# A change to a kernel

A Trainium2 kernel in raw Bass. Each change is traced through the code before it is run; then its result is given, and at the end why.

## The inputs

From the reference program:

~~~python
kernel_name = 'mk_gnn_resnorm_d2_gnn_r8_b892a2'
~~~

The reference program's inputs, by name, type and shape:

~~~text
x: float32 [12500, 32]
src: int32 [200000]
dst: int32 [200000]
edge_attr_3: float32 [200000, 3]
edge_attr_32: float32 [200000, 32]
edge_attr_4: float32 [200000, 4]
edge_weight: float32 [200000]
L0_gnn_W1: float32 [32, 64]
L0_gnn_b1: float32 [64]
L0_gnn_W2: float32 [64, 256]
L0_gnn_b2: float32 [256]
L0_gnn_si_w0: float32 [8, 8]
L0_gnn_si_w1: float32 [8, 8]
L1_gnn_w1: float32 [1, 64]
L1_gnn_b1: float32 [64]
L1_gnn_w2: float32 [64, 384]
L1_gnn_b2: float32 [384]
~~~

## The kernel

This version passes the check below. Parts that the changes do not touch are left out, as marked.

~~~python
from contextlib import ExitStack
from math import pi, sqrt
import numpy as np
import concourse.bass as bass
from concourse import mybir
F32, BF16, I32 = mybir.dt.float32, mybir.dt.bfloat16, mybir.dt.int32
ALU = mybir.AluOpType
ACT = mybir.ActivationFunctionType
AX_X = mybir.AxisListType.X
P = 128
N_NODES, N_EDGES = 12500, 200000
MUL, FEAT = 8, 32
HID = 64
TILES = 16
CHUNK = TILES * P
RING = 2
CHUNKS = -(-N_EDGES // (CHUNK * RING)) * RING
ROUNDS = CHUNKS // RING
EDGES = CHUNKS * CHUNK
SETS = 4
SET = CHUNK // SETS
# ... lines 22 to 30 left out
MM = MUL * MUL
W_PATHS, PATHS = (4, 7), (6, 7)
# ... lines 33 to 41 stand in the diff
ALPHA, C110, SI_SCALE = 0.25, 1.0 / sqrt(3.0), 1.0 / sqrt(MUL)
# ... lines 43 to 48 left out
K_11_0 = NORM1 * Y0 / sqrt(3.0)
K_11_1 = NORM1 * Y1 / sqrt(6.0)
K_11_2 = NORM1 * sqrt(3.0 / (8 * pi))
class Steps:
    def __init__(self, eng, sem, base=0):
        self.eng, self.sem, self.base, self.n = eng, sem, base, 0
    def done(self, instruction):
        instruction.then_inc(self.sem, 1)
        self.n += 1
# ... lines 58 to 64 stand in the diff
    frame_dram = nc.dram_tensor("frames", [P, CHUNKS * TILES * GEO[1]], F32).ap()
    off_dram = nc.dram_tensor("window_offsets", [N_GROUPS], I32).ap()
    rem_dram = nc.dram_tensor("window_remainders", [N_GROUPS], F32).ap()
    with ExitStack() as ctx:
        def sb(name, shape, dt=F32):
            return ctx.enter_context(nc.sbuf_tensor(name, shape, dt))
        def psum(name, shape, dt=F32):
            return ctx.enter_context(nc.psum_tensor(name, shape, dt))
        def sem(name):
            return ctx.enter_context(nc.semaphore(name))
        def slots(make):
            return [make(z) for z in range(RING)]
# ... lines 77 to 79 left out
        offs0 = sb("offs0", [1, GROUPS + N_GROUPS], I32)
# ... lines 81 to 88 stand in the diff
        eps = sb("eps", [P, 1])
# ... lines 90 to 94 left out
        dst_i = sb("dst_i", [P, 4 * GROUP], I32)
# ... lines 96 to 102 stand in the diff
        span_max = sb("span_max", [P, 2])
# ... lines 104 to 108 left out
        rem_i = sb("rem_i", [P, 4], I32)
# ... lines 110 to 118 stand in the diff
        last_part = slots(lambda z: sb(f"last_part{z}", [P, TILES, FEAT], BF16))
        q_sb = slots(lambda z: sb(f"q{z}", [P, TILES * PATHS[1] * MUL]))
        split = slots(lambda z: sb(f"split{z}", [P, GROUPS, 2 * FEAT]))
# ... lines 122 to 135 stand in the diff
        frames_stored = [sem(f"frames_stored{b}") for b in range(2)]
        windows_known = sem("windows_known")
        spans_reduced = sem("spans_reduced")
# ... lines 139 to 145 stand in the diff
        lengths_ready = sem("lengths_ready")
        frames_ready = sem("frames_ready")
        w2_scaled = sem("w2_scaled")
        var_ready = sem("var_ready")
# ... lines 150 to 157 left out
        class LayerSemaphores:
            def __init__(self, n):
                self.per_chunk = []
                def ring(name, count=1):
                    made = slots(lambda z: sem(f"l{n}_{name}{z}"))
                    self.per_chunk += [(semaphore, count) for semaphore in made]
# ... lines 164 to 170 stand in the diff
                self.rows_copied = ring("rows_copied")
                self.q_completed = ring("q_completed")
                self.geo_used = ring("geo_used")
                self.hidden_summed = ring("hidden_summed", 2)
# ... lines 175 to 182 stand in the diff
                self.onehot_ready = ring("onehot_ready")
                self.scattered = ring("scattered")
                self.windows_split = ring("windows_split")
                self.dve_body = sem(f"l{n}_dve_body")
                self.dve_prologue = sem(f"l{n}_dve_prologue")
# ... lines 188 to 202 stand in the diff
            return eng.value_load(passes_i[0:1, 0:1], min_val=1, max_val=PASSES_ALL)
# ... lines 204 to 208 left out
        def _(sp):
            sp.dma_start(dst_i[0:N_GROUPS // 4, :], dst_rows).then_inc(loaded["dst_rows"], 16)
            sp.dma_start(w1_sb[:], w1_0).then_inc(loaded["weights"], 16)
            sp.dma_start(b1_sb[:, 0:1], b1_0).then_inc(loaded["weights"], 16)
# ... lines 213 to 219 stand in the diff
            sp.dma_start(table[:, 0:BLOCKS, :], x_nodes).then_inc(loaded["nodes"], 16)
            sp.dma_start(dst_t[:], dst).then_inc(loaded["dst"], 16)
            for s in layers:
                for semaphore, count in s.per_chunk:
                    sp.sem_inc(semaphore, count)
            sp.dma_start(rel_sb[:], rel).then_inc(loaded["rel"], 16)
            def stream(n, count):
                s = layers[n]
                with sp.Fori(0, count) as j:
                    with sp.Fori(0, ROUNDS) as i:
# ... lines 230 to 234 left out
                        for z in range(RING):
                            k = i * RING + z
                            if n == 0:
                                sp.wait_ge(s.hidden_summed[z], r * 2)
                                sp.dma_start(mlp_sb[z][:, 0:SET], feat[bass.ds(k, 1)].rearrange("k p c -> p (k c)")
# ... lines 240 to 248 stand in the diff
            sp.dma_start(x1.rearrange("(b p) f -> p b f", p=P), table[:, 0:BLOCKS, :]).then_inc(x1_stored, 16)
            stream(1, count)
            sp.wait_ge(nodes_ready, 2)
            whole = N_NODES // P
# ... lines 253 to 257 left out
        def _(pool):
            nc.gpsimd.iota(iota[:], pattern=[[1, P]], base=0, channel_multiplier=0,
# ... lines 260 to 270 stand in the diff
            def gather(n, z, r):
                s = layers[n]
                pool.wait_ge(s.rows_read[z], r)
# ... lines 274 to 304 left out
        def _(act):
# ... lines 306 to 314 left out
            def store_frames():
# ... lines 316 to 318 left out
                for part in range(FRAME_PARTS):
                    cols = PART_TILES * GEO[1]
                    act.wait_ge(frames_ready, part + 1)
                    act.dma_start(frame_dram[:, part * cols:(part + 1) * cols],
# ... lines 323 to 343 stand in the diff
                if n == 0:
# ... lines 345 to 361 left out
            def complete_q(z, r):
                s = layers[1]
                q = q_sb[z][:].rearrange("p (t a i) -> p t a i", t=TILES, i=MUL)
                act.wait_ge(s.rows_read[z], r + 1)
                nc.scalar.activation(q[:, :, 1, :], q[:, :, 3, :], ACT.Copy).then_inc(s.q_completed[z], 1)
# ... lines 367 to 378 left out
            def one_hots(n, z, steps):
                s = layers[n]
                for half in range(2):
                    steps.need(steps.n - 1 + half)
# ... lines 383 to 403 stand in the diff
                s = layers[n]
                def body(i, z, r, last, steps):
                    k = i * RING + z
                    z1, r1 = next_chunk(z, r)
                    tail = last and z == RING - 1
# ... lines 409 to 413 left out
                    if not last:
# ... lines 415 to 440 stand in the diff
                    steps = Steps(act, s.act_steps, (r0 - 1) * (RING * 3))
# ... lines 442 to 452 left out
                    for half in range(2):
                        distances(n, 0, r0, half, steps)
# ... lines 455 to 461 stand in the diff
                        r = round_of(act, j, i)
# ... lines 463 to 487 left out
        def _(pe):
# ... lines 489 to 496 left out
            def sum_hidden(n, z, r, half):
# ... lines 498 to 501 left out
                else:
                    pe.wait_ge(s.hidden_ready[z], r * 2 + 1)
                nc.tensor.matmul(hps[:], w1_sb[:, half, :], mlp_sb[z][:, 0:SET], start=True, stop=True
                                 ).then_inc(s.hidden_summed[z], 1)
# ... lines 506 to 512 stand in the diff
                    if q >= 2:
                        pe.wait_ge(s.weights_used[z], r * H + (q - 1))
                    elif first:
# ... lines 516 to 548 stand in the diff
            def loop(n, count):
                H = HALVES[n]
                def body(z, r, last):
                    z1, r1 = next_chunk(z, r)
                    if last and z == RING - 1:
                        scatter(n, z, r)
# ... lines 555 to 572 stand in the diff
                with pe.Fori(0, count) as j:
                    r0 = round_of(pe, j, 0)
# ... lines 575 to 578 left out
                    if n == 0:
# ... lines 580 to 586 stand in the diff
                        for z in range(RING):
                            body(z, r, False)
                    r = round_of(pe, j, ROUNDS - 1)
                    for z in range(RING):
# ... lines 591 to 600 stand in the diff
            st = Steps(dve, setup_steps)
            def chain(instruction):
                st.need(st.done(instruction))
# ... lines 604 to 625 left out
            chain(nc.vector.tensor_single_scalar(rem_i[:], start_i[:], P - 1, ALU.bitwise_and))
# ... lines 627 to 646 stand in the diff
# ... lines 647 to 724 left out
            def q_a(z):
                return q_sb[z][:, 0:TILES * 3 * MUL].rearrange("p (t a i) -> p t a i", t=TILES, a=3)
            def q_b(z):
                return q_sb[z][:, TILES * 3 * MUL:TILES * 6 * MUL].rearrange("p (t m i) -> p t m i", t=TILES, m=3)
            def q_all(z):
                return q_sb[z][:].rearrange("p (t a i) -> p t a i", t=TILES, i=MUL)
            def harmonics(z):
# ... lines 732 to 774 stand in the diff
                nc.vector.tensor_tensor(rest[z][:], msg[z][:], upper(msg[z][:]), ALU.subtract).then_inc(s.rest_ready[z], 1)
            def cut_rest(n, z, r):
                s = layers[n]
                dve.wait_ge(s.rest_ready[z], r + 1)
                nc.vector.tensor_tensor(last_part[z][:], rest[z][:], upper(rest[z][:]), ALU.subtract
                                        ).then_inc(s.parts_ready[z], 1)
# ... lines 781 to 795 left out
            def project_sum(n, z):
                s = layers[n]
                if n == 0:
                    ins = nc.vector.tensor_reduce(
                        q_a(z)[:, :, 1, :], t_a[:, 0:TILES * 3 * MUL].rearrange("p (t i m) -> p t i m", t=TILES, m=3),
                        AX_X, ALU.add)
                else:
                    ins = nc.vector.tensor_reduce(
                        q_sb[z][:].rearrange("p (t c) -> p t c", t=TILES)[:, :, 3 * MUL:6 * MUL],
                        t_a[:].rearrange("p (t c m) -> p t c m", t=TILES, m=3), AX_X, ALU.add)
                ins.then_inc(s.rows_read[z], 1)
# ... lines 807 to 816 left out
            def add_window(g, cols, z, st):
                if g:
                    st.need(add_window.last)
                window = flat[:, bass.ds(cols[g], 2 * FEAT)]
                add_window.last = st.done(nc.vector.tensor_tensor(window, window, split[z][:, g, :], ALU.add))
            def load_columns(k):
                _, cols = nc.values_load_multi_w_load_instructions(
                    offs[0:1, bass.ds(k * GROUPS, GROUPS)], engines=(mybir.EngineType.DVE,), min_val=0,
                    max_val=(BLOCKS - 1) * FEAT)
                return cols
            def body0(i, z, r, st, tail):
# ... lines 828 to 903 stand in the diff
# ... lines 904 to 908 left out
                if not tail:
                    multiply(1, z1, r1, 3)
                    multiply(1, z1, r1, 4)
# ... lines 912 to 942 stand in the diff
                    project_sum(1, z)
# ... lines 944 to 951 stand in the diff
# ... lines 952 to 1022 left out
def kernel(x, src, dst, edge_attr_3, edge_attr_32, edge_attr_4, edge_weight, L0_gnn_W1, L0_gnn_b1, L0_gnn_W2,
# ... lines 1024 to 1026 left out
    def padded(a, n, value):
        a = np.asarray(a)
        return np.concatenate([a, np.full((n - a.shape[0], *a.shape[1:]), value, a.dtype)])
    def by_partition(a):
        return np.swapaxes(a.reshape(CHUNKS, TILES, P, *a.shape[1:]), 1, 2)
    def all_by_partition(a):
        return np.swapaxes(by_partition(a), 0, 1).reshape(P, CHUNKS * TILES, *a.shape[1:])
# ... lines 1034 to 1040 stand in the diff
    b1_0 = np.asarray(L0_gnn_b1).reshape(HID, 1)
    S = np.zeros((4, FEAT, 4, FEAT), np.float32)
    for b in range(4):
        S[b, :MUL, b, :MUL] = np.asarray(L0_gnn_si_w0)
        for m in range(3):
# ... lines 1046 to 1055 stand in the diff
    R00, R01, R10 = uv, MM + uv, 2 * MM + uv
    R0, R1, R2 = (3 * MM + uv * 3 + l for l in range(3))
    arrays = {
# ... lines 1059 to 1063 left out
        "dst_rows": dst_p.reshape(N_GROUPS // 4, 4 * GROUP),
# ... lines 1065 to 1078 stand in the diff
    args, ins = {}, {}
    for name, a in arrays.items():
        ins[f"in_{name}"] = np.ascontiguousarray(a)
        args[name] = nc.dram_tensor(f"in_{name}", a.shape, mybir.dt.from_np(a.dtype), kind="ExternalInput").ap()
# ... lines 1083 to 1086 left out
~~~

## The check

Each version is built for the chip and then run in the instruction-level simulator with its race detector on. The run must end, and the outputs must be finite and agree with the reference within bounds. A version can fail by a data race, a semaphore race, a deadlock, NaN or inf, wrong values, a read of memory that it has not written, or a refusal by the build. The simulator fills memory that was never written with NaN and refuses most reads of bytes that still belong to an earlier tile. The race detector takes semaphore waits and drains, with what follows from them, as order. Queue order serves between TensorE's matmuls and transposes, except in the row-tile case below; on another engine it does not order a compute instruction's write after an earlier compute instruction's read, whatever the distance. It also counts as data races, when nothing orders them, two engines on one PSUM bank and 32-partition quadrant, reads included; two matmuls from different row tiles of one tiling mode into one bank and quadrant; and two Pool instructions in which different Q7 cores both read or both write the same 16 partitions, the cores being counted from each operand's start partition. A wait on an engine's compute instruction covers its earlier compute instructions. Most reads of SBUF or PSUM bytes last written under another tensor's name are refused, padding included.

## Change 1, to the kernel above

~~~diff
--- before.py
+++ after.py
@@ -33,9 +33,11 @@
 HALF_TILES = (4, 2)
 HALVES = tuple(TILES // h for h in HALF_TILES)
 PLAN = TILES + 2 * GROUPS
-PE_TILES = ((0, 8), (0, 9))
-PE_HALVES = tuple(-(-PE_TILES[n][1] // HALF_TILES[n]) for n in range(2))
-DVE_SUMS = (((8, 12), (12, 16)), ((9, 12), (12, 16)))
+PE_SUMS = (((0, 8), (8, 12)), ((0, 6), (6, 12)))
+PE_TILES = 12
+DVE_TILES = TILES - PE_TILES
+BANKS = 2
+MLP_LOADS = (1, 2)
 GEO = (4, 9)
 FRAME_PARTS = 4
 PART_TILES = CHUNKS * TILES // FRAME_PARTS
@@ -58,7 +60,7 @@
         return self.n
     def need(self, n):
         self.eng.wait_ge(self.sem, self.base + n)
-BODY_STEPS, PROLOGUE_STEPS, TAIL_STEPS = (9, 10), (6, 7), (10, 12)
+BODY_STEPS, PROLOGUE_STEPS, TAIL_STEPS = (8, 9), (5, 6), (10, 12)
 def build(nc, x, x_nodes, x_self, src, dst, dst_rows, sh, feat, rel, dist, identity, w1_0, b1_0, w2_0, si, w1_1, b1_1,
           w2_1, out):
     x1 = nc.dram_tensor("x1_rows", [BLOCKS * P, FEAT], F32).ap()
@@ -81,8 +83,12 @@
         offs = sb("offs", [1, GROUPS + N_GROUPS], I32)
         w1_sb = sb("w1_sb", [P, 2, P])
         b1_sb = sb("b1_sb", [P, 2])
-        w1c_sb = sb("w1c_sb", [HID, 1])
-        w2_sb = [sb(f"w2_sb{n}", [P, W_PATHS[n], MM]) for n in range(2)]
+        w1c_sb = sb("w1c_sb", [P, 1])
+        w2_sb = [sb(f"w2_sb{n}", [P, 2, W_PATHS[n], MM]) for n in range(2)]
+        w2_oi = [sb(f"w2_oi{n}", [P, W_PATHS[n] * MM]) for n in range(2)]
+        bias_parts = [sb(f"bias_parts{n}", [P, 2, W_PATHS[n] * MM], BF16) for n in range(2)]
+        part_rows = sb("part_rows", [P, 3])
+        ones = sb("ones", [P, P], BF16)
         ident = sb("ident", [P, P])
         iota = sb("iota", [P, P])
         iota_p = sb("iota_p", [P, 1])
@@ -96,7 +102,7 @@
         dst_t = sb("dst_t", [P, CHUNKS * TILES], I32)
         rem_sb = sb("rem_sb", [P, N_GROUPS])
         si_sb = sb("si_sb", [P, P])
-        w2_tmp = sb("w2_tmp", [P, MM])
+        w2_tmp = sb("w2_tmp", [P, 2, MM])
         lowest = sb("lowest", [P, 4])
         highest = sb("highest", [P, 4])
         span = sb("span", [P, 4])
@@ -110,9 +116,9 @@
         rem_f = sb("rem_f", [P, 4])
         src_sb = slots(lambda z: sb(f"src{z}", [P, TILES], I32))
         geo_sb = slots(lambda z: sb(f"geo{z}", [P, TILES * max(GEO)]))
-        mlp_sb = slots(lambda z: sb(f"mlp{z}", [P, CHUNK]))
+        mlp_sb = slots(lambda z: sb(f"mlp{z}", [P, CHUNK // 2]))
         rows = slots(lambda z: sb(f"rows{z}", [P, TILES, FEAT]))
-        hidden = sb("hidden", [P, RING, CHUNK])
+        hidden = sb("hidden", [P, RING, CHUNK // 2])
         plan_sb = slots(lambda z: sb(f"slot_plan{z}", [P, PLAN]))
         gap = sb("gap", [P, TILES, P], BF16)
         onehot = slots(lambda z: sb(f"onehot{z}", [P, TILES, P], BF16))
@@ -122,14 +128,14 @@
         msg = slots(lambda z: sb(f"msg{z}", [P, TILES, FEAT]))
         rest = slots(lambda z: sb(f"rest{z}", [P, TILES, FEAT]))
         prod = sb("prod", [P, TILES * PATHS[1] * MM])
-        sums = sb("sums", [P, TILES * PATHS[1] * MUL])
+        sums = slots(lambda z: sb(f"sums{z}", [P, TILES * PATHS[1] * MUL]))
         t_a = sb("t_a", [P, TILES * 9 * MUL])
         t_b = sb("t_b", [P, TILES * 9 * MUL])
         xs = prod[:, 0:SELF_CHUNKS * P].rearrange("p (s c) -> p s c", c=P)
         wps = psum("wps", [P, 4 * 512])
         hps = psum("hps", [P, SET])
-        acc = slots(lambda z: psum(f"acc{z}", [P, 512]))
-        red = psum("red", [P, 512])
+        acc = psum("acc", [P, 512])
+        red = psum("red", [P, BANKS * 512])
         loaded = {n: sem(f"{n}_loaded") for n in
                   ("dst_rows", "dst", "rel", "nodes", "self", "weights", "l1_weights", "rem", "offs")}
         windows_stored = sem("windows_stored")
@@ -139,7 +145,6 @@
         spans_known = sem("spans_known")
         consts_ready = sem("consts_ready")
         iota_ready = sem("iota_ready")
-        hidden_filled = sem("hidden_filled")
         self_ready = sem("self_ready")
         self_added = sem("self_added")
         lengths_squared = sem("lengths_squared")
@@ -164,7 +169,7 @@
                     return made
                 self.src_loaded = ring("src_loaded", 16)
                 self.geo_loaded = ring("geo_loaded", 16)
-                self.mlp_loaded = ring("mlp_loaded", 16)
+                self.mlp_loaded = ring("mlp_loaded", 16 * MLP_LOADS[n])
                 self.rows_gathered = slots(lambda z: sem(f"l{n}_rows_gathered{z}"))
                 self.counts_reset = sem(f"l{n}_counts_reset")
                 self.rows_read = ring("rows_read")
@@ -175,8 +180,8 @@
                 self.hidden_ready = ring("hidden_ready", 2)
                 self.weights_ready = ring("weights_ready", HALVES[n])
                 self.weights_used = ring("weights_used", HALVES[n])
-                self.products_summed = ring("products_summed")
-                self.sums_copied = ring("sums_copied")
+                self.products_summed = ring("products_summed", BANKS)
+                self.sums_copied = ring("sums_copied", BANKS)
                 self.messages_ready = ring("messages_ready")
                 self.rest_ready = ring("rest_ready")
                 self.parts_ready = ring("parts_ready")
@@ -188,15 +193,19 @@
                 self.dve_tail = sem(f"l{n}_dve_tail")
                 self.act_steps = sem(f"l{n}_act_steps")
         layers = [LayerSemaphores(0), LayerSemaphores(1)]
+        def upper_row(ap):
+            return ap.bitcast(BF16)[:, 1::2]
         def upper(ap):
             return ap.bitcast(BF16)[:, :, 1::2]
         def products(n):
-            if n == 0:
-                return prod[:, 0:TILES * 6 * MM].rearrange("p (i h t c) -> p i h t c", i=MUL, h=2, t=TILES)
-            return prod[:].rearrange("p (i h t c) -> p i h t c", i=MUL, h=1, t=TILES)
-        def sums_by_half(n):
-            h = 2 - n
-            return sums[:, 0:TILES * PATHS[n] * MUL].rearrange("p (h t c) -> p h t c", h=h, t=TILES)
+            return prod[:, 0:PE_TILES * PATHS[n] * MM].rearrange("p (i h t c) -> p i h t c", i=MUL, h=2 - n, t=PE_TILES)
+        def products_oi(n):
+            return prod[:, PE_TILES * PATHS[n] * MM:TILES * PATHS[n] * MM].rearrange(
+                "p (h t c i) -> p h t c i", i=MUL, h=2 - n, t=DVE_TILES)
+        def summed_by_dve(n, q):
+            return q * HALF_TILES[n] >= PE_TILES
+        def sums_by_half(n, z):
+            return sums[z][:, 0:TILES * PATHS[n] * MUL].rearrange("p (h t c) -> p h t c", h=2 - n, t=TILES)
         block = ctx.enter_context(nc.Block())
         def passes(eng):
             eng.wait_ge(windows_known, 1)
@@ -213,7 +222,7 @@
             sp.dma_start(w2_sb[0][:], w2_0).then_inc(loaded["weights"], 16)
             sp.dma_start(ident[:], identity).then_inc(loaded["weights"], 16)
             sp.dma_start(w1c_sb[:], w1_1).then_inc(loaded["l1_weights"], 16)
-            sp.dma_start(b1_sb[0:HID, 1:2], b1_1).then_inc(loaded["l1_weights"], 16)
+            sp.dma_start(b1_sb[:, 1:2], b1_1).then_inc(loaded["l1_weights"], 16)
             sp.dma_start(w2_sb[1][:], w2_1).then_inc(loaded["l1_weights"], 16)
             sp.dma_start(xs, x_self).then_inc(loaded["self"], 16)
             sp.dma_start(si_sb[:], si).then_inc(loaded["self"], 16)
@@ -240,9 +249,10 @@
                                              ).then_inc(s.mlp_loaded[z], 16)
                             else:
                                 sp.wait_ge(s.hidden_ready[z], r * 2)
-                                sp.dma_start(mlp_sb[z][0:HID, :],
-                                             dist[bass.ds(k, 1), :].broadcast_to([HID, CHUNK])
-                                             ).then_inc(s.mlp_loaded[z], 16)
+                                for a in range(2):
+                                    sp.dma_start(mlp_sb[z][a * HID:(a + 1) * HID, :],
+                                                 dist[bass.ds(k, 1), a, :].broadcast_to([HID, CHUNK // 2])
+                                                 ).then_inc(s.mlp_loaded[z], 16)
             count = passes(sp)
             stream(0, count)
             sp.wait_ge(nodes_ready, 1)
@@ -260,11 +270,6 @@
                            allow_small_or_imprecise_dtypes=True)
             nc.gpsimd.iota(iota_p[:], pattern=[[0, 1]], base=0, channel_multiplier=1,
                            allow_small_or_imprecise_dtypes=True).then_inc(iota_ready, 1)
-            pool.wait_ge(iota_ready, 1)
-            nc.gpsimd.memset(hidden[HID:P, :, :], 0.0).then_inc(hidden_filled, 1)
-            pool.wait_ge(hidden_filled, 1)
-            nc.gpsimd.memset(hidden[HID:HID + 1, :, :], 1.0).then_inc(hidden_filled, 1)
-            pool.wait_ge(hidden_filled, 2)
             pool.wait_ge(spans_reduced, 1)
             nc.gpsimd.partition_all_reduce(span_max[:, 1:2], span_max[:, 0:1], P,
                                            bass.bass_isa.ReduceOp.max).then_inc(spans_known, 1)
@@ -323,21 +328,18 @@
                                   prod[:, part % 2 * cols:part % 2 * cols + cols]).then_inc(frames_stored[part % 2], 16)
             def hide(n, z, r, half):
                 s = layers[n]
-                c0 = half * 2 * SET
                 if half == 0:
                     act.wait_ge(s.weights_ready[z], r * HALVES[n])
                 if n == 0:
                     act.wait_ge(s.hidden_summed[z], r * 2 + half + 1)
-                    nc.scalar.activation(hidden[0:HID, z, c0:c0 + SET], hps[0:HID, :], ACT.Relu,
-                                         bias=b1_sb[0:HID, 0:1])
-                    nc.scalar.activation(hidden[0:HID, z, c0 + SET:c0 + 2 * SET], hps[HID:P, :], ACT.Relu,
-                                         bias=b1_sb[HID:P, 0:1]).then_inc(s.hidden_ready[z], 1)
+                    nc.scalar.activation(hidden[:, z, half * SET:(half + 1) * SET], hps[:], ACT.Relu,
+                                         bias=b1_sb[:, 0:1]).then_inc(s.hidden_ready[z], 1)
                 else:
                     if half == 0:
-                        act.wait_ge(s.mlp_loaded[z], r * 16 + 16)
-                    nc.scalar.activation(hidden[0:HID, z, c0:c0 + 2 * SET], mlp_sb[z][0:HID, c0:c0 + 2 * SET],
-                                         ACT.Relu, bias=b1_sb[0:HID, 1:2], scale=w1c_sb[:, 0:1]
-                                         ).then_inc(s.hidden_ready[z], 1)
+                        act.wait_ge(s.mlp_loaded[z], r * 32 + 32)
+                    nc.scalar.activation(hidden[:, z, half * SET:(half + 1) * SET],
+                                         mlp_sb[z][:, half * SET:(half + 1) * SET], ACT.Relu,
+                                         bias=b1_sb[:, 1:2], scale=w1c_sb[:, 0:1]).then_inc(s.hidden_ready[z], 1)
             def load_geo(n, k, z, r):
                 s = layers[n]
                 act.wait_ge(s.geo_used[z], r)
@@ -383,21 +385,21 @@
                     t0, t1 = half * TILES // 2, (half + 1) * TILES // 2
                     ins = nc.scalar.activation(onehot[z][:, t0:t1, :], gap[:, t0:t1, :], ACT.Relu, scale=-1.0, bias=1.0)
                 ins.then_inc(s.onehot_ready[z], 1)
-            def copy_sums(n, z, r):
-                s = layers[n]
-                a, b = PE_TILES[n]
+            def copy_sums(n, z, r, bank):
+                s = layers[n]
+                a, b = PE_SUMS[n][bank]
                 cols = (b - a) * PATHS[n] * MUL
-                act.wait_ge(s.products_summed[z], r + 1)
-                nc.scalar.activation(sums_by_half(n)[:, :, a:b, :],
-                                     red[:, 0:cols].rearrange("p (h t c) -> p h t c", h=2 - n, t=b - a), ACT.Copy
-                                     ).then_inc(s.sums_copied[z], 1)
+                act.wait_ge(s.products_summed[z], r * BANKS + bank + 1)
+                nc.scalar.activation(sums_by_half(n, z)[:, :, a:b, :],
+                                     red[:, bank * 512:bank * 512 + cols].rearrange("p (h t c) -> p h t c", h=2 - n, t=b - a),
+                                     ACT.Copy).then_inc(s.sums_copied[z], 1)
             def split_windows(n, z, r):
                 s = layers[n]
                 act.wait_ge(s.scattered[z], r + 1)
                 for g in range(GROUPS):
                     for w in range(2):
                         ins = nc.scalar.activation(split[z][:, g, w * FEAT:(w + 1) * FEAT],
-                                                   acc[z][:, g * FEAT:(g + 1) * FEAT], ACT.Identity,
+                                                   acc[:, g * FEAT:(g + 1) * FEAT], ACT.Identity,
                                                    scale=plan_sb[z][:, TILES + g * 2 + w:TILES + g * 2 + w + 1])
                 ins.then_inc(s.windows_split[z], 1)
             def loop(n, count):
@@ -415,26 +417,28 @@
                         load_geo(n, k + RING, z, r + 1)
                     if not tail:
                         distances(n, z1, r1, 1, steps)
-                        if n == 0:
+                    if n == 0:
+                        if not tail:
                             one_hots(n, z1, steps)
-                    if not last:
-                        hide(n, z, r + 1, 0)
-                        if n == 1:
+                            copy_sums(n, z1, r1, 0)
+                            copy_sums(n, z1, r1, 1)
+                        if not last:
+                            hide(n, z, r + 1, 0)
                             hide(n, z, r + 1, 1)
-                    if n == 1:
+                        split_windows(n, z, r)
+                    else:
+                        if not last:
+                            hide(n, z, r + 1, 0)
+                            hide(n, z, r + 1, 1)
                         if not tail:
+                            copy_sums(n, z1, r1, 0)
                             one_hots(n, z1, steps)
                         if not last:
                             copy_rows(n, i + 1, z, r + 1)
-                    if n == 0:
-                        split_windows(n, z, r)
+                        if not tail:
+                            copy_sums(n, z1, r1, 1)
                         if not last:
-                            hide(n, z, r + 1, 1)
-                    if n == 1 and not last:
-                        complete_q(z, r + 1)
-                    if not tail:
-                        copy_sums(n, z1, r1)
-                    if n == 1:
+                            complete_q(z, r + 1)
                         split_windows(n, z, r)
                 with act.Fori(0, count) as j:
                     r0 = round_of(act, j, 0)
@@ -455,7 +459,8 @@
                     one_hots(n, 0, steps)
                     if n == 1:
                         copy_rows(n, 0, 1, r0)
-                    copy_sums(n, 0, r0)
+                    for bank in range(BANKS):
+                        copy_sums(n, 0, r0, bank)
                     if n == 1:
                         complete_q(1, r0)
                     with act.Fori(0, ROUNDS - 1) as i:
@@ -506,7 +511,6 @@
             def weigh(n, z, r, halves, first=False):
                 s = layers[n]
                 H, T = HALVES[n], HALF_TILES[n]
-                w2 = w2_sb[n][:].rearrange("p a c -> p (a c)")
                 for q in halves:
                     if q == 0 or q == H // 2:
                         pe.wait_ge(s.hidden_ready[z], r * 2 + (1 if q == 0 else 2))
@@ -516,33 +520,42 @@
                         pe.wait_ge(s.weights_used[1 - z], r * H)
                     else:
                         pe.wait_ge(s.weights_used[1 - z], (r + z) * H + (q - 1))
-                    for t in range(T):
-                        col = (q % 2) * 1024 + t * (1024 // T)
-                        e0 = (q * T + t) * P
-                        ins = nc.tensor.matmul(wps[:, col:col + W_PATHS[n] * MM], hidden[:, z, e0:e0 + P], w2,
-                                               start=True, stop=True)
+                    oi = int(summed_by_dve(n, q))
+                    w2 = w2_oi[n][:] if oi else w2_sb[n][:, 0].rearrange("p a c -> p (a c)")
+                    C, B = W_PATHS[n] * MM, T // 2
+                    base = (q % 2) * 1024
+                    for a in range(2):
+                        nc.tensor.matmul(wps[:, base + a * 512:base + a * 512 + B * C], ones[a * HID:(a + 1) * HID, :],
+                                         bias_parts[n][a * HID:(a + 1) * HID, oi:oi + 1, :].broadcast_to([HID, B, C]),
+                                         start=True, stop=False)
+                    for b in range(B):
+                        e0 = (q * B + b) * P
+                        for a in range(2):
+                            col = base + a * 512 + b * C
+                            ins = nc.tensor.matmul(wps[:, col:col + C], hidden[a * HID:(a + 1) * HID, z, e0:e0 + P],
+                                                   w2[a * HID:(a + 1) * HID, :], start=False, stop=(b == B - 1))
                     ins.then_inc(s.weights_ready[z], 1)
-            def sum_products(n, z, r):
-                s = layers[n]
-                a, b = PE_TILES[n]
+            def sum_products(n, z, r, bank):
+                s = layers[n]
+                a, b = PE_SUMS[n][bank]
                 cols = (b - a) * PATHS[n] * MUL
                 pr = products(n)
-                pe.wait_ge(s.weights_used[z], r * HALVES[n] + PE_HALVES[n])
-                pe.wait_ge(s.sums_copied[1 - z], r + z)
+                pe.wait_ge(s.weights_used[z], r * HALVES[n] + -(-b // HALF_TILES[n]))
+                pe.wait_ge(s.sums_copied[1 - z], (r + z) * BANKS - (BANKS - 1 - bank))
                 for i in range(MUL):
-                    ins = nc.tensor.matmul(red[:, 0:cols], ident[:], pr[:, i, :, a:b, :], start=(i == 0),
-                                           stop=(i == MUL - 1))
+                    ins = nc.tensor.matmul(red[:, bank * 512:bank * 512 + cols], ident[:], pr[:, i, :, a:b, :],
+                                           start=(i == 0), stop=(i == MUL - 1))
                 ins.then_inc(s.products_summed[z], 1)
             def scatter(n, z, r):
                 s = layers[n]
                 pe.wait_ge(s.onehot_ready[z], r + 1)
                 pe.wait_ge(s.parts_ready[z], r + 1)
-                pe.wait_ge(s.windows_split[z], r)
+                pe.wait_ge(s.windows_split[1 - z], r + z)
                 cut = (upper(msg[z][:]), upper(rest[z][:]), last_part[z][:])
                 for t in range(TILES):
                     g, tg = divmod(t, GROUP_TILES)
                     for part in range(3):
-                        ins = nc.tensor.matmul(acc[z][:, g * FEAT:(g + 1) * FEAT], onehot[z][:, t, :],
+                        ins = nc.tensor.matmul(acc[:, g * FEAT:(g + 1) * FEAT], onehot[z][:, t, :],
                                                cut[part][:, t, :], start=(tg == 0 and part == 0),
                                                stop=(tg == GROUP_TILES - 1 and part == 2))
                 ins.then_inc(s.scattered[z], 1)
@@ -555,18 +568,19 @@
                         return
                     if n == 0:
                         weigh(n, z1, r1, range(2, H))
+                        sum_products(n, z1, r1, 0)
+                        sum_products(n, z1, r1, 1)
                         if not last:
                             sum_hidden(n, z, r + 1, 0)
                         scatter(n, z, r)
                         if not last:
                             sum_hidden(n, z, r + 1, 1)
-                        sum_products(n, z1, r1)
-                        if not last:
                             weigh(n, z, r + 1, (0, 1))
                     else:
-                        weigh(n, z1, r1, range(2, H - 2))
-                        sum_products(n, z1, r1)
-                        weigh(n, z1, r1, range(H - 2, H))
+                        weigh(n, z1, r1, range(2, 5))
+                        sum_products(n, z1, r1, 0)
+                        weigh(n, z1, r1, range(5, H))
+                        sum_products(n, z1, r1, 1)
                         if not last:
                             weigh(n, z, r + 1, (0, 1))
                         scatter(n, z, r)
@@ -580,7 +594,8 @@
                         for half in range(2):
                             sum_hidden(n, 1, r0, half)
                     weigh(n, 0, r0, range(2, H))
-                    sum_products(n, 0, r0)
+                    for bank in range(BANKS):
+                        sum_products(n, 0, r0, bank)
                     weigh(n, 1, r0, (0, 1))
                     with pe.Fori(0, ROUNDS - 1) as i:
                         r = round_of(pe, j, i)
@@ -591,10 +606,10 @@
                         body(z, r, True)
             pe.wait_ge(loaded["weights"], 64)
             pe.wait_ge(consts_ready, 1)
+            count = passes(pe)
             pe.wait_ge(w2_scaled, 1)
-            pe.wait_ge(hidden_filled, 2)
-            count = passes(pe)
             loop(0, count)
+            pe.wait_ge(w2_scaled, 2)
             loop(1, count)
         @block.vector
         def _(dve):
@@ -627,20 +642,39 @@
             chain(nc.vector.tensor_copy(rem_f[:], rem_i[:]))
             dve.nop().then_inc(windows_known, 1)
             dve.wait_ge(loaded["weights"], 64)
+            def split_bias(n):
+                C = W_PATHS[n] * MM
+                whole = w2_sb[n][:, 1].rearrange("p a c -> p (a c)")
+                middle, low, kept = t_a[:, 0:C], t_b[:, 0:C], sums[0][:, 0:C]
+                st.done(nc.vector.tensor_copy(w2_oi[n][:].rearrange("p (a o i) -> p a o i", o=MUL, i=MUL),
+                                              w2_sb[n][:, 0].rearrange("p a (i o) -> p a o i", o=MUL)))
+                st.done(nc.vector.tensor_scalar(kept, upper_row(whole), part_rows[:, 0:1], None, ALU.mult))
+                chain(nc.vector.tensor_tensor(middle, whole, upper_row(whole), ALU.subtract))
+                st.done(nc.vector.tensor_tensor(low, middle, upper_row(middle), ALU.subtract))
+                chain(nc.vector.scalar_tensor_tensor(out=kept, in0=upper_row(middle), scalar=part_rows[:, 1:2], in1=kept,
+                                                     op0=ALU.mult, op1=ALU.add))
+                chain(nc.vector.scalar_tensor_tensor(out=bias_parts[n][:, 0, :], in0=low, scalar=part_rows[:, 2:3],
+                                                     in1=kept, op0=ALU.mult, op1=ALU.add))
+                chain(nc.vector.tensor_copy(bias_parts[n][:, 1, :].rearrange("p (a o i) -> p a o i", o=MUL, i=MUL),
+                                            bias_parts[n][:, 0, :].rearrange("p (a i o) -> p a o i", i=MUL, o=MUL)))
+                dve.nop().then_inc(w2_scaled, 1)
+            st.done(nc.vector.memset(ones[:], 1.0))
+            st.done(nc.vector.tensor_tensor(part_rows[:], ident[:, 0:3], ident[:, HID:HID + 3], ALU.add))
             chain(nc.vector.tensor_scalar(w2_sb[0][:], w2_sb[0][:], ALPHA, None, ALU.mult))
-            st.done(nc.vector.tensor_scalar(w2_sb[0][:, 1, :], w2_sb[0][:, 1, :], C110, None, ALU.mult))
+            chain(nc.vector.tensor_scalar(w2_sb[0][:, :, 1, :], w2_sb[0][:, :, 1, :], C110, None, ALU.mult))
+            split_bias(0)
             dve.wait_ge(loaded["l1_weights"], 48)
             w2 = w2_sb[1]
             for path, factor in ((3, K_11_2), (0, K_00), (1, K_01), (2, K_10), (6, K_11_1)):
-                st.done(nc.vector.tensor_scalar(w2[:, path, :], w2[:, path, :], factor, None, ALU.mult))
+                st.done(nc.vector.tensor_scalar(w2[:, :, path, :], w2[:, :, path, :], factor, None, ALU.mult))
             st.need(st.n)
-            chain(nc.vector.tensor_scalar(w2_tmp[:], w2[:, 3, :], -1.0 / 3.0, None, ALU.mult))
-            chain(nc.vector.scalar_tensor_tensor(out=w2[:, 4, :], in0=w2[:, 4, :], scalar=K_11_0, in1=w2_tmp[:],
+            chain(nc.vector.tensor_scalar(w2_tmp[:], w2[:, :, 3, :], -1.0 / 3.0, None, ALU.mult))
+            chain(nc.vector.scalar_tensor_tensor(out=w2[:, :, 4, :], in0=w2[:, :, 4, :], scalar=K_11_0, in1=w2_tmp[:],
                                                  op0=ALU.mult, op1=ALU.add))
-            st.done(nc.vector.tensor_tensor(w2[:, 3, :], w2[:, 3, :], w2[:, 4, :], ALU.add))
-            chain(nc.vector.tensor_tensor(w2[:, 5, :], w2[:, 4, :], w2[:, 6, :], ALU.add))
-            chain(nc.vector.tensor_tensor(w2[:, 4, :], w2[:, 4, :], w2[:, 6, :], ALU.subtract))
-            dve.nop().then_inc(w2_scaled, 1)
+            st.done(nc.vector.tensor_tensor(w2[:, :, 3, :], w2[:, :, 3, :], w2[:, :, 4, :], ALU.add))
+            chain(nc.vector.tensor_tensor(w2[:, :, 5, :], w2[:, :, 4, :], w2[:, :, 6, :], ALU.add))
+            chain(nc.vector.tensor_tensor(w2[:, :, 4, :], w2[:, :, 4, :], w2[:, :, 6, :], ALU.subtract))
+            split_bias(1)
             dve.wait_ge(loaded["nodes"], 16)
             st.done(nc.vector.memset(table[:, BLOCKS, :], 0.0))
             for r in range(-(-SELF_CHUNKS // 4)):
@@ -732,43 +766,44 @@
                 return geo_sb[z][:, 0:TILES * GEO[0]].rearrange("p (t c) -> p t c", c=GEO[0])
             def frames(z):
                 return geo_sb[z][:].rearrange("p (t f m) -> p t f m", t=TILES, m=3)
-            def sums_of(n, half=0):
-                return sums_by_half(n)[:, half].rearrange("p t (a o) -> p t a o", o=MUL)
+            def sums_of(n, z, half=0):
+                return sums_by_half(n, z)[:, half].rearrange("p t (a o) -> p t a o", o=MUL)
             def multiply(n, z, r, q):
                 s = layers[n]
                 T = HALF_TILES[n]
                 t0 = q * T
-                C = PATHS[n] * MM
                 w = wps[:, (q % 2) * 1024:(q % 2) * 1024 + 1024].rearrange("p (t c) -> p t c", t=T)
-                pr = products(n)
                 dve.wait_ge(s.weights_ready[z], r * HALVES[n] + q + 1)
+                oi = summed_by_dve(n, q)
+                if oi:
+                    d0 = t0 - PE_TILES
+                    out = [products_oi(n)[:, h, d0:d0 + T].rearrange("p t (a o) i -> p t a o i", o=MUL)
+                           for h in range(2 - n)]
+                else:
+                    out = [products(n)[:, :, h, t0:t0 + T, :].rearrange("p i t (a o) -> p t a i o", o=MUL)
+                           for h in range(2 - n)]
                 if n == 0:
                     nc.vector.tensor_tensor(
-                        pr[:, :, 1, t0:t0 + T, :].rearrange("p i t (m o) -> p t m i o", m=3),
-                        w[:, :, 3 * MM:4 * MM].rearrange("p t (i o) -> p t i o", o=MUL).unsqueeze(2)
+                        out[1], w[:, :, 3 * MM:4 * MM].rearrange("p t (i o) -> p t i o", o=MUL).unsqueeze(2)
                         .broadcast_to([P, T, 3, MUL, MUL]),
-                        q_b(z)[:, t0:t0 + T].unsqueeze(4).broadcast_to([P, T, 3, MUL, MUL]), ALU.mult)
+                        q_b(z)[:, t0:t0 + T].unsqueeze(3 if oi else 4).broadcast_to([P, T, 3, MUL, MUL]), ALU.mult)
                     if q == 0:
+                        dve.wait_ge(s.rows_read[z], r + 1)
                         dve.wait_ge(s.rows_copied[z], r + 1)
                     ins = nc.vector.tensor_tensor(
-                        pr[:, :, 0, t0:t0 + T, :].rearrange("p i t (a o) -> p t a i o", a=3),
-                        w[:, :, 0:3 * MM].rearrange("p t (a i o) -> p t a i o", a=3, o=MUL),
-                        q_a(z)[:, t0:t0 + T].unsqueeze(4).broadcast_to([P, T, 3, MUL, MUL]), ALU.mult)
+                        out[0], w[:, :, 0:3 * MM].rearrange("p t (a i o) -> p t a i o", a=3, o=MUL),
+                        q_a(z)[:, t0:t0 + T].unsqueeze(3 if oi else 4).broadcast_to([P, T, 3, MUL, MUL]), ALU.mult)
                 else:
                     if q == 0:
                         dve.wait_ge(s.q_completed[z], r + 1)
                     ins = nc.vector.tensor_tensor(
-                        pr[:, :, 0, t0:t0 + T, :].rearrange("p i t (a o) -> p t a i o", a=7),
-                        w[:, :, 0:C].rearrange("p t (a i o) -> p t a i o", a=7, o=MUL),
-                        q_all(z)[:, t0:t0 + T].unsqueeze(4).broadcast_to([P, T, 7, MUL, MUL]), ALU.mult)
+                        out[0], w[:, :, 0:PATHS[1] * MM].rearrange("p t (a i o) -> p t a i o", a=7, o=MUL),
+                        q_all(z)[:, t0:t0 + T].unsqueeze(3 if oi else 4).broadcast_to([P, T, 7, MUL, MUL]), ALU.mult)
                 ins.then_inc(s.weights_used[z], 1)
-            def sum_tiles(n, z, r, which, st):
-                s = layers[n]
-                t0, t1 = DVE_SUMS[n][which]
-                dve.wait_ge(s.weights_used[z], r * HALVES[n] + -(-t1 // HALF_TILES[n]))
-                st.done(nc.vector.tensor_reduce(
-                    sums_by_half(n)[:, :, t0:t1, :], products(n)[:, :, :, t0:t1, :].rearrange("p i h t c -> p h t c i"),
-                    AX_X, ALU.add))
+            def sum_tiles(n, z, r, st):
+                s = layers[n]
+                dve.wait_ge(s.weights_used[z], r * HALVES[n] + HALVES[n])
+                st.done(nc.vector.tensor_reduce(sums_by_half(n, z)[:, :, PE_TILES:TILES, :], products_oi(n), AX_X, ALU.add))
             def cut_message(n, z, r):
                 s = layers[n]
                 dve.wait_ge(s.messages_ready[z], r + 1)
@@ -828,76 +863,71 @@
                 s = layers[0]
                 k = i * RING + z
                 z1, r1 = next_chunk(z, r)
-                sm, sm_v = sums_of(0, 0), sums_of(0, 1)
+                sm, sm_v = sums_of(0, z, 0), sums_of(0, z, 1)
                 cols = load_columns(k)
                 if not tail:
                     projected = project(0, i + z, z1, r1, st)
-                st.need(0)
-                dve.wait_ge(s.windows_split[z1], r + z)
-                add_window(0, cols, z1, st)
-                add_window(1, cols, z1, st)
-                if not tail:
                     scaled = scale_rows(z1, st)
-                add_window(2, cols, z1, st)
-                if not tail:
                     st.need(projected)
                     project_sum(0, z1)
+                    st.need(scaled)
+                    multiply(0, z1, r1, 0)
+                st.need(0)
                 along = t_b[:, 0:TILES * 3 * MUL].rearrange("p (t o m) -> p t o m", t=TILES, m=3)
-                dve.wait_ge(s.sums_copied[z], r + 1)
+                dve.wait_ge(s.sums_copied[z], r * BANKS + BANKS)
                 nc.vector.tensor_tensor(
                     along, sm[:, :, 2, :].unsqueeze(3).broadcast_to([P, TILES, MUL, 3]),
                     harmonics(z)[:, :, 1:4].unsqueeze(2).broadcast_to([P, TILES, MUL, 3]), ALU.mult
                 ).then_inc(s.geo_used[z], 1)
                 nc.vector.tensor_tensor(msg[z][:, :, 0:MUL], sm[:, :, 0, :], sm[:, :, 1, :], ALU.add)
-                add_window(3, cols, z1, st)
+                if not tail:
+                    multiply(0, z1, r1, 1)
                 dve.wait_ge(s.geo_used[z], r + 1)
                 nc.vector.tensor_tensor(
                     vec_im(msg[z][:, :, MUL:FEAT]), along, sm_v.rearrange("p t m o -> p t o m"), ALU.add
                 ).then_inc(s.messages_ready[z], 1)
                 if not tail:
-                    st.need(scaled)
-                    dve.wait_ge(s.rows_read[z1], r1 + 1)
-                    multiply(0, z1, r1, 0)
-                    multiply(0, z1, r1, 1)
+                    multiply(0, z1, r1, 2)
                 cut_message(0, z, r)
-                if not tail:
-                    multiply(0, z1, r1, 2)
-                cut_rest(0, z, r)
+                dve.wait_ge(s.windows_split[z1], r + z)
+                add_window(0, cols, z1, st)
                 if not tail:
                     multiply(0, z1, r1, 3)
-                    for which in range(len(DVE_SUMS[0])):
-                        sum_tiles(0, z1, r1, which, st)
+                cut_rest(0, z, r)
+                add_window(1, cols, z1, st)
+                if not tail:
+                    sum_tiles(0, z1, r1, st)
+                add_window(2, cols, z1, st)
+                add_window(3, cols, z1, st)
             def prologue0(r, st):
                 projected = project(0, 0, 0, r, st)
                 scaled = scale_rows(0, st)
                 st.need(projected)
                 project_sum(0, 0)
                 st.need(scaled)
-                dve.wait_ge(layers[0].rows_read[0], r + 1)
                 for q in range(HALVES[0]):
                     multiply(0, 0, r, q)
-                for which in range(len(DVE_SUMS[0])):
-                    sum_tiles(0, 0, r, which, st)
+                sum_tiles(0, 0, r, st)
             def body1(i, z, r, st, last, tail):
                 s = layers[1]
                 k = i * RING + z
                 z1, r1 = next_chunk(z, r)
-                sm = sums_of(1)
+                sm = sums_of(1, z)
+                cols = load_columns(k)
                 if not tail:
                     st.need(-1)
                     multiply(1, z1, r1, 0)
                 st.need(0)
-                dve.wait_ge(s.sums_copied[z], r + 1)
+                dve.wait_ge(s.sums_copied[z], r * BANKS + BANKS)
                 pair = sm[:, :, 0:4, :].rearrange("p t (b a) o -> p t b a o", a=2)
                 st.done(nc.vector.tensor_tensor(
                     msg[z][:, :, 0:2 * MUL].rearrange("p t (b o) -> p t b o", b=2), pair[:, :, :, 0, :],
                     pair[:, :, :, 1, :], ALU.add))
-                if not tail:
-                    multiply(1, z1, r1, 1)
                 framed = st.done(nc.vector.tensor_tensor(
                     msg[z][:, :, 2 * MUL:FEAT].rearrange("p t (b o) -> p t b o", b=2), sm[:, :, 4:6, :],
                     sm[:, :, 6:7, :].broadcast_to([P, TILES, 2, MUL]), ALU.add))
                 if not tail:
+                    multiply(1, z1, r1, 1)
                     multiply(1, z1, r1, 2)
                 st.need(framed)
                 turned = t_b[:].rearrange("p (t f c) -> p t f c", t=TILES, f=3)
@@ -912,31 +942,28 @@
                 dve.wait_ge(s.geo_used[z], r + 1)
                 nc.vector.tensor_reduce(msg[z][:, :, MUL:FEAT], turned.rearrange("p t f c -> p t c f"), AX_X, ALU.add
                                         ).then_inc(s.messages_ready[z], 1)
+                dve.wait_ge(s.windows_split[z1], r + z)
+                add_window(0, cols, z1, st)
+                cut_message(1, z, r)
+                add_window(1, cols, z1, st)
                 if not tail:
                     multiply(1, z1, r1, 5)
-                cut_message(1, z, r)
-                if not last:
-                    projected = project(1, i + 1, z, r + 1, st)
                 cut_rest(1, z, r)
-                cols = load_columns(k)
-                dve.wait_ge(s.windows_split[z1], r + z)
-                add_window(0, cols, z1, st)
-                if not last:
-                    st.need(projected)
-                    project_sum(1, z)
-                add_window(1, cols, z1, st)
-                if not tail:
-                    sum_tiles(1, z1, r1, 0, st)
                 add_window(2, cols, z1, st)
                 if not tail:
                     multiply(1, z1, r1, 6)
+                if not last:
+                    projected = project(1, i + 1, z, r + 1, st)
                 add_window(3, cols, z1, st)
                 if not tail:
                     multiply(1, z1, r1, 7)
                 if not last:
+                    st.need(projected)
+                    project_sum(1, z)
+                if not tail:
+                    sum_tiles(1, z1, r1, st)
+                if not last:
                     differ(z, r + 1, st)
-                if not tail:
-                    sum_tiles(1, z1, r1, 1, st)
             def prologue1(r, st):
                 for z in range(RING):
                     st.need(project(1, 0, z, r, st))
@@ -944,8 +971,7 @@
                     st.need(differ(z, r, st))
                 for q in range(HALVES[1]):
                     multiply(1, 0, r, q)
-                for which in range(len(DVE_SUMS[1])):
-                    sum_tiles(1, 0, r, which, st)
+                sum_tiles(1, 0, r, st)
             def body(n, i, z, r, st, last, tail):
                 if n == 0:
                     body0(i, z, r, st, tail)
@@ -1034,7 +1060,8 @@
     x = np.asarray(x)
     x_pad = padded(x, SELF_CHUNKS * 4 * P, 0)
     dst_p = padded(dst, EDGES, -1)
-    feat = padded(edge_attr_32, EDGES, 0).reshape(CHUNKS, SETS, SET, FEAT)
+    tiles = np.arange(TILES).reshape(SETS // 2, 2, 2, 2).swapaxes(1, 2).ravel()
+    feat = padded(edge_attr_32, EDGES, 0).reshape(CHUNKS, TILES, P, FEAT)[:, tiles].reshape(CHUNKS, SETS, SET, FEAT)
     W1 = np.zeros((SETS, FEAT, 2, 2, HID), np.float32)
     for s in range(SETS):
         W1[s, :, s // 2, s % 2, :] = np.asarray(L0_gnn_W1)
@@ -1046,10 +1073,10 @@
             S[b, MUL + m::3, b, MUL + m::3] = np.asarray(L0_gnn_si_w1)
     def with_bias(w, b, paths):
         cols = np.concatenate([c.ravel() for c in paths])
-        out = np.zeros((P, len(cols)), np.float32)
-        out[:HID] = np.asarray(w)[:, cols]
-        out[HID] = np.asarray(b)[cols]
-        return out.reshape(P, len(paths), MM)
+        out = np.empty((P, 2, len(cols)), np.float32)
+        out[:HID, 0] = out[HID:, 0] = np.asarray(w)[:, cols]
+        out[:, 1] = np.asarray(b)[cols]
+        return out.reshape(P, 2, len(paths), MM)
     i, o = np.arange(MUL)[:, None], np.arange(MUL)[None, :]
     w000, w011, w101, w110 = (p * MM + i * MUL + o for p in range(4))
     uv = o * MUL + i
@@ -1065,14 +1092,15 @@
         "sh": by_partition(padded(edge_attr_4, EDGES, 0)).reshape(CHUNKS, P, TILES * GEO[0]),
         "feat": np.swapaxes(feat, 2, 3).reshape(CHUNKS, P, SET),
         "rel": all_by_partition(padded(edge_attr_3, EDGES, 1)),
-        "dist": padded(edge_weight, EDGES, 0).reshape(CHUNKS, CHUNK),
+        "dist": padded(edge_weight, EDGES, 0).reshape(CHUNKS, TILES // 2, 2, P).swapaxes(1, 2).reshape(
+            CHUNKS, 2, CHUNK // 2),
         "identity": np.eye(P, dtype=np.float32),
         "w1_0": W1.reshape(P, 2, 2 * HID),
         "b1_0": np.concatenate([b1_0, b1_0]),
         "w2_0": with_bias(L0_gnn_W2, L0_gnn_b2, (w000, w110, w011, w101)),
         "si": S.reshape(P, P),
-        "w1_1": np.asarray(L1_gnn_w1).reshape(HID, 1),
-        "b1_1": np.asarray(L1_gnn_b1).reshape(HID, 1),
+        "w1_1": np.tile(np.asarray(L1_gnn_w1).reshape(HID, 1), (2, 1)),
+        "b1_1": np.tile(np.asarray(L1_gnn_b1).reshape(HID, 1), (2, 1)),
         "w2_1": with_bias(L1_gnn_w2, L1_gnn_b2, (R00, R01, R10, R2, R0, R0, R1)),
     }
     nc = bacc.Bacc("TRN2", target_bir_lowering=False, num_devices=1)
~~~

### Trace

1. Diff in order.
 - Constants: `PE_SUMS` has two banks per layer, `PE_TILES` = 12, `DVE_TILES` = 4, `BANKS` = 2. Step constants drop by one, except `TAIL_STEPS`.
 - SBUF: `w2_sb` gains a weight/bias axis; `w2_oi`, `bias_parts`, `part_rows`, `ones` are new; `mlp` and `hidden` are halved; `sums` is per slot.
 - PSUM: `acc` becomes one bank, `red` two.
 - Semaphores: `mlp_loaded` 32 in layer 1; `products_summed` and `sums_copied` count 2; `hidden_filled` goes.
 - Views `products_oi`, `sums_by_half(n, z)`; SP loads `dist` twice; Pool memsets removed.
 - ACT: `hide`, `copy_sums` per bank, new body order.
 - PE: `weigh` in 64-row halves with a bias matmul; `sum_products` per bank; `scatter` on one `acc`; loop order.
 - DVE: `split_bias`, `multiply` with two layouts, one `sum_tiles`, reordered `body0` and `body1`.
 - Host: `feat`, `dist`, `with_bias` layouts.

2. Does space hold? PSUM is 4 + 1 + 1 + 2 = 8 banks, exactly the eight that exist. In SBUF, `mlp` and `hidden` free 16 KiB per partition and the new tensors take about 12.5 KiB, so usage falls.

3. Do the half-arrays pair the right tiles? Layer 0: host set 2·s2+y holds tiles s2·8+x·4+y·2+w, and `hide` puts them in group y, column s2·4+x·2+w. `weigh` for q=2·s2+x, a=y, b=w writes `base + a*512 + b*256`, which `multiply` reads as local tile 2a+b, i.e. 4q+2a+b. Equal. Layer 1: `dist` puts tile 2q+a in group a, column q; `col = base + a*512`. Equal.

4. Do two row tiles meet in one bank? a=0 writes only the first bank of each pair and a=1 only the second, in both layers. The bias matmul with `start=True` uses that same a and bank, so its clearing of the bank's bits precedes its own group's accumulation and reaches no other group. The Trainium skill's PSUM page gives that clearing extent as one bank times the written quadrants. Closed.

5. Are the bias parts written and right? `ones` and `part_rows` are covered by the following `chain`. `kept`, `middle`, `low` are written before each read with a `chain` between. Rows 0, 1, 2 (and 64, 65, 66) hold the upper, middle and low pieces, so a sum over 64 rows restores the fp32 bias. `w2_scaled` reaches 1, then 2, and PE waits for 1 and then 2. `hidden` is now written on all 128 partitions by `hide`, so the removed memsets leave no unwritten bytes.

6. Are the bank counts right? SP credits each ring, so rounds start at r=1. `copy_sums` waits 2r+bank+1: 3 and 4 for r=1, over credit 2. `sum_products` for z=0, r=1 waits `sums_copied[1]` ≥ 1 and 2, met by the credit; z=1, r=1 waits `sums_copied[0]` ≥ 3 and 4, the chunk just before. `scatter` for z=0 waits `windows_split[1]` ≥ r and for z=1 `windows_split[0]` ≥ r+1, again the previous chunk, so one `acc` bank is protected.

7. In `body0`, `multiply(0, z1, r1, 0)` now precedes the wait on `sums_copied`. Could it overwrite products that PE still sums? It waits `weights_ready[z1]`, whose matmuls PE issues after `sum_products` of the current chunk, and that wait covers PE's earlier instructions. The q_b read follows `st.need(scaled)`, and the q_a read also follows the added `rows_read` wait. Closed.

8. Can layer 0 block? DVE multiplies 0, 1, 2 come before the `windows_split` wait, which concerns chunk c−1; PE sums bank 1 after three multiplies; ACT then copies both banks, hides and splits. No cycle appears. In layer 1, PE's `weigh(z, r+1, (0, 1))` needs multiply 7, which waits on nothing from chunk c's scatter. No cycle there.

9. Step counts: `body0` loses one `sum_tiles`, 9 to 8; `body1` 10 to 9; prologues lose one each. The use of `TAIL_STEPS` stands in left-out lines; a tail body has no `sum_tiles` before or after the change, so its own count does not move.

10. `body1` keeps `st.need(-1)` before `multiply(1, z1, r1, 0)`. Which step does it now leave uncovered? Before, a body ended with `differ(z, r + 1, st)` and then `sum_tiles(1, z1, r1, 1, st)`, so need(-1) covered `differ`. Now the end is `sum_tiles(1, z1, r1, st)` and then `differ(z, r + 1, st)`. With nine steps per body, need(-1) waits for step 8, `sum_tiles`; step 9 is `differ`.

11. Who reads what `differ` writes? Take body c−1 with z=0, r=1: it prepares chunk z=0, r=2 by `project`, `project_sum`, `differ(0, 2)`. Body c has z=1, r=1, so z1=0, r1=2, and its first datapath instruction is `multiply(1, 0, 2, 0)`, reading `q_all(0)`, all seven paths. `differ`'s body is left out; the prologue, however, waits `st.need(differ(z, r, st))` before the multiplies, and the old order was covered by need(-1), so it is a producer of that q.

12. Does another wait close it? At q=0 `multiply` waits `q_completed[z] >= r + 1`. `complete_q` on ACT waits only `rows_read[z]`, incremented by `project_sum`, which DVE issues before `differ`. `weights_ready` comes from PE after waits on `weights_used`, all from multiplies before `differ`. `load_columns` at the body's head is a register load, with no printed wait on the step semaphore. `st.need(0)` follows the multiply. Nothing printed covers `differ`.

13. Does the Vector queue order it? The Trainium skill's VectorE page says the pipeline's own drain does not make a same-engine read-after-write safe. `differ` and `multiply` are adjacent Vector datapath instructions, one writing and one reading `q_sb[z1]`, so the pair is unordered at each non-first layer-1 body that follows a preparing body.

14. Weighing: layouts, banks, counts and bias all close. The standing fault is the moved `differ` against the unchanged `st.need(-1)`, present on every schedule in layer 1. Its one uncertainty is the unprinted body of `differ`. The forecast is a data race on `q_sb`.

Verdict before the run: it fails with a data race (chance of passing: 15 in 100).

### Result

The version failed with a data race.

~~~text
RaceCondition: Single-core race (core 0)
READ(q0) without proper synchronization with prior op WRITE(q0) which is DVE instruction #2345, but this READ is only synchronized with DVE instructions through #2344.
Prior Instruction I-3602 : DVE TensorTensor wait:S[l1_rows_read0]>=R[DVE_tmp_3599] out=[dt.float32@q0_set+48:[[896, 128], [56, 16], [1, 8]]] in=[dt.float32@q0_set+32:[[896, 128], [56, 16], [1, 8]], dt.float32@q0_set+40:[[896, 128], [56, 16], [1, 8]]] op=AluOpType.subtract  update:S[l1_dve_body]++1
Current Instruction I-3657 : DVE TensorTensor wait:S[l1_q_completed0]>=R[DVE_tmp_3599] out=[dt.float32@prod_set:[[7168, 128], [8, 14], [672, 8], [1, 8]]] in=[dt.float32@wps_set:[[2048, 128], [512, 2], [1, 448]], dt.float32@q0_set:[[896, 128], [1, 112], [0, 8]]] op=AluOpType.mult  update:S[l1_weights_used0]++1
~~~

## Trying a fix

Step 10 found this fault. The prior instruction, I-3602 (#2345), is `differ` writing `q0` from column 48; the read is I-3657, `multiply(1, 0, r1, 0)`. `st.need(-1)` orders only through #2344, `sum_tiles`. The wait must count one step more.

~~~diff
--- before.py
+++ after.py
@@ -916,5 +916,5 @@
                 cols = load_columns(k)
                 if not tail:
-                    st.need(-1)
+                    st.need(0)
                     multiply(1, z1, r1, 0)
                 st.need(0)
~~~

`st.need(0)` waits for every counted step of earlier bodies, `differ` included, before the multiply reads `q_sb[z1]`. The same count is already waited for just after that multiply, so no step total or space changes. Those steps depend only on earlier work, so no cycle is expected. What remains is a second fault later in layer 1, in its reordered bodies or its tail, hidden so far because the run stopped here. Chance of passing: 82 in 100.

The patched version passed the check.

The pass confirms that waiting for the previous body's last step orders `differ` before the multiply, with the change kept whole. It shows nothing of a chip, where the patched version was not run. The patch cures the fault. It gives up only the overlap of those two instructions, which was the fault.

## Why change 1 failed

The deciding rule is in the Trainium skill's VectorE page: the pipeline drain does not make a same-engine read-after-write safe. Before the change a `sum_tiles` stood behind `differ` at the body's end, so `st.need(-1)` reached `differ` and left out a step that the first multiply does not read. The chip lacks a guarantee too; no chip run is shown, so whether stale values would appear there is open.

The trace in hindsight. The forecast was right, by the right cause. Steps 10 to 13 decided it, and they hold.

Step 13's adjacency holds in the printed lines: only the next body's `load_columns` comes between, and it is a register load, not a datapath instruction.

Steps 9 and 11 rested on left-out lines: the use of `TAIL_STEPS` and the body of `differ`. The failing run settles the second, since its prior instruction writes q0 and increments `l1_dve_body`. For the first, the patched version passed with the step constants as the change set them. Step 2's space figure was an estimate; the build accepted the allocation.

To carry over. When the tail of a loop body is reordered, check which step a relative wait such as `st.need(-1)` at the next body's head now leaves uncovered, and whether the first instructions there read what that step writes.
